# A change to a kernel

A Trainium2 kernel in raw Bass. Each change is traced through the code before it is run; then its result is given, and at the end why.

## The inputs

From the reference program:

~~~python
kernel_name = 'mk_cond_resid_d4_seqx_r4_8ca259'
~~~

The reference program's inputs, by name, type and shape:

~~~text
x: float32 [64, 64, 512]
itok_B_0_3: int32 [64]
itok_B_0_6: int32 [64]
itok_B_0_7: int32 [64]
itok_B_1_198: int32 [64]
L0_cond_W_base: float32 [512, 512]
L0_cond_Wt: float32 [512, 512]
L0_cond_A: float32 [4, 16, 512]
L0_cond_B_w: float32 [4, 512, 16]
L0_cond_Wp: float32 [512, 512]
L0_cond_scaling: float32 [4]
L1_cond_W: float32 [512, 512]
L1_cond_A: float32 [8, 16, 512]
L1_cond_Bm: float32 [8, 512, 16]
L1_cond_scalings: float32 [8]
L2_cond_weights: float32 [8, 64, 64]
L3_cond_weights: float32 [200, 64, 64]
~~~

## The kernel

This version passes the check below. Parts that the changes do not touch are left out, as marked.

~~~python
from contextlib import ExitStack
import concourse.bass as bass
from concourse import mybir
ALU = mybir.AluOpType
ACT = mybir.ActivationFunctionType
F32 = mybir.dt.float32
F32R = mybir.dt.float32r
I32 = mybir.dt.int32
PART = 128
BATCH = 64
SEQ = 64
D = 512
RANK = 16
E0 = 4
# ... lines 15 to 17 left out
KC = D // PART
PAIRS = BATCH * SEQ // PART
QUAD = 4
QUADS = PAIRS // QUAD
R0 = E0 * RANK
R1 = E1 * RANK
EF = E0 * E1
ZR = 4 * RANK
def wait(eng, sem, value):
    if not isinstance(value, int) or value > 0:
        eng.wait_ge(sem, value)
def build(nc, x, e0_ids, e1_ids, e2_ids, e3_ids, w_base, w_t, a0, b0, w_p, s0, w1, a1, b1, s1, w2, w3, out):
    ctx = ExitStack()
    with ctx:
        def sb(name, shape, dt=F32, of=ctx):
            return of.enter_context(nc.sbuf_tensor(name, shape, dt))
        def sem(name):
            return ctx.enter_context(nc.semaphore(name))
        v_table = nc.dram_tensor("v_table", [R0 + R1, D], F32, kind="Internal").ap()
        ident = sb("ident", [PART, PART])
        ident2 = sb("ident2", [PART, SEQ])
        fold = sb("fold", [PART, R0], F32R)
        owner = sb("owner", [PART, E1])
        owner0 = sb("owner0", [PART, E0])
        ids = sb("ids", [PART, 4, BATCH], I32)
        code_part = sb("code_part", [1, 3, BATCH], I32)
        ef_code = sb("ef_code", [1, PAIRS], I32)
        g_code = sb("g_code", [1, QUADS], I32)
        lane = sb("lane", [PART, PAIRS], I32)
        lane64 = sb("lane64", [PART, PAIRS], I32)
        w3_rows = sb("w3_rows", [PART, PAIRS], I32)
# ... lines 49 to 52 left out
        v_rows = sb("v_rows", [PART, 2, QUADS], I32)
        first = ExitStack()
        w1_sb = sb("w1_sb", [PART, KC, D], of=first)
        wp_sb = sb("wp_sb", [PART, KC, D], of=first)
        first.close()
        g01 = sb("g01", [PART, 2, KC, D], F32R)
        second = ExitStack()
        wb_sb = sb("wb_sb", [PART, KC, D], of=second)
        wt_sb = sb("wt_sb", [PART, KC, D], of=second)
        second.close()
        u_sel = [sb(f"u_sel{n}", [PART, KC, 2, ZR // 2]) for n in range(2)]
        v_sel = sb("v_sel", [PART, 2, D])
# ... lines 65 to 74 stand in the diff
        a1_sb = sb("a1_sb", [PART, D])
        b0_sb = sb("b0_sb", [PART, E0, KC, RANK])
        b1_sb = sb("b1_sb", [PART, E1, KC, RANK])
# ... lines 78 to 87 stand in the diff
        u0T = sb("u0T", [PART, D], F32R)
        gu1T = sb("gu1T", [PART, D])
        gu1 = sb("gu1", [PART, KC, E1, RANK])
        v1 = sb("v1", [PART, D])
        cross_all = sb("cross_all", [PART, E1, E0, RANK])
        cross = sb("cross", [PART, 2, EF * RANK], F32R)
        v0g1 = sb("v0g1", [R0, D])
        u_tab = sb("u_tab", [PART, KC, E0 + EF, RANK])
        w2T = sb("w2T", [PART, E2, SEQ])
        w3_all = sb("w3_all", [PART, PAIRS, SEQ])
# ... lines 98 to 100 left out
        x_raw = sb("x_raw", [PART, QUAD, D])
        z = sb("z", [PART, 2, SEQ])
        y_ps = ctx.enter_context(nc.psum_tensor("y_ps", [PART, 2, D], F32))
        o_ps = [ctx.enter_context(nc.psum_tensor(f"o_ps{n}", [PART, D], F32)) for n in range(QUAD)]
        z_ps = ctx.enter_context(nc.psum_tensor("z_ps", [PART, D], F32))
        p_ps = ctx.enter_context(nc.psum_tensor("p_ps", [PART, D], F32))
        bank = [y_ps[:, 0, :], p_ps[:, :], y_ps[:, 1, :], o_ps[2][:, :],
                o_ps[0][:, :], o_ps[1][:, :], z_ps[:, :], o_ps[3][:, :]]
        ones_set = sem("ones_set")
        ident_set = sem("ident_set")
        ident2_set = sem("ident2_set")
        ids_in, e3_in = sem("ids_in"), sem("e3_in")
        a1_in = sem("a1_in")
        w1_in = [sem(f"w1_in{k}") for k in range(KC)]
# ... lines 115 to 121 stand in the diff
        b_scaled = sem("b_scaled")
        w3_plus = sem("w3_plus")
        setup_ps = sem("setup_ps")
        setup_act = sem("setup_act")
        setup_dve = sem("setup_dve")
        table_out = sem("table_out")
        iota_set, code_step, code_set, rows_set = sem("iota_set"), sem("code_step"), sem("code_set"), sem("rows_set")
        v_rows_set = sem("v_rows_set")
        w2_placed = sem("w2_placed")
        p_done, p_set = sem("p_done"), sem("p_set")
        x_in = [sem(f"x_in{h}") for h in range(2)]
        y_done, yh_set, yl_set = sem("y_done"), sem("yh_set"), sem("yl_set")
        yf_set = sem("yf_set")
        u_placed = sem("u_placed")
        z_done, z_set = sem("z_done"), sem("z_set")
        v_in = sem("v_in")
        v_done = sem("v_done")
        o_done, o_set, o_set_dve = sem("o_done"), sem("o_set"), sem("o_set_dve")
        o_out = [sem(f"o_out{h}") for h in range(2)]
        x_rows = x.rearrange("(n b) s d -> n (b s) d", b=2).rearrange("n p d -> p n d")
# ... lines 142 to 157 stand in the diff
        DVE_DONE = {name: n + 1 for n, name in enumerate(DVE_STEPS)}
        place = {name: n for n, name in enumerate(ORDER)}
        def y_of(u):
            return y_ps[:, :, D // 2 * (u % 2):D // 2 * (u % 2) + D // 2].rearrange("p b (k t) -> p b k t", k=KC)
        def z_rows(u, b):
            at = SEQ // 2 * (2 * (u % 2) + (b + u // 2) % 2)
            return slice(at, at + SEQ // 2)
        def next_half(i, h):
            return i + (h + 1) // 2, (h + 1) % 2
        def bank_of(name):
            return bank[ORDER[name]]
        block = ctx.enter_context(nc.Block())
        @block.sync
        def _(sp):
            w1_rows = w1.rearrange("(c p) d -> p c d", p=PART)
            wb_rows = w_base.rearrange("(c p) d -> p c d", p=PART)
            wp_rows = w_p.rearrange("(c p) d -> p c d", p=PART)
            def load_wb(k):
                sp.dma_start(wb_sb[:, k, :], wb_rows[:, k, :]).then_inc(wb_in[k], 16)
            for c in range(KC):
                sp.dma_start(w1_sb[:, c, :], w1_rows[:, c, :]).then_inc(w1_in[c], 16)
            for k in range(2):
# ... lines 180 to 185 stand in the diff
            sp.dma_start(ids[:, 3, :], e3_ids.partition_broadcast(PART)).then_inc(e3_in, 16)
            sp.dma_start(a1_sb[:, :], a1.rearrange("f r d -> (f r) d")).then_inc(a1_in, 16)
# ... lines 188 to 200 stand in the diff
                sp.wait_ge(o_set_dve, 2 * i + h + 1)
                sp.dma_start(out_rows[:, bass.ds(QUAD * i + 2 * h, 2), :],
                             o_sb[:, 2 * h:2 * h + 2, :]).then_inc(o_out[h], 16)
            for h in range(2):
                load(0, h)
            sp.wait_ge(setup_act, ACT_DONE["v1"])
            sp.dma_start(v_table[R0:, :], v1[:, :]).then_inc(table_out, 16)
            sp.wait_ge(setup_act, ACT_DONE["v0g1"])
            sp.dma_start(v_table[0:R0, :], v0g1[:, :]).then_inc(table_out, 16)
# ... lines 210 to 217 left out
            with sp.Fori(1, QUADS - 2) as i:
                turn(i)
            turn(QUADS - 2, 1)
            turn(QUADS - 1, 0)
            for u in range(QUAD):
                store_last(u)
            for h in range(2):
                sp.wait_ge(o_out[h], 16 * (QUADS - 1) + 32)
        @block.gpsimd
        def _(pool):
            nc.gpsimd.memset(ident[:, :], 0.0).then_inc(ones_set, 1)
            nc.gpsimd.iota(lane[:, :], pattern=[[0, PAIRS]], base=0, channel_multiplier=1).then_inc(iota_set, 1)
# ... lines 230 to 233 left out
            nc.gpsimd.affine_select(out=owner[:, :], in_=owner[:, :], compare_op=ALU.is_ge, fill=0.0,
                                    base=0, pattern=[[-RANK, E1]], channel_multiplier=1).then_inc(ones_set, 1)
            pool.wait_ge(ones_set, 3)
            nc.gpsimd.affine_select(out=owner[:, :], in_=owner[:, :], compare_op=ALU.is_ge, fill=0.0,
                                    base=RANK - 1, pattern=[[RANK, E1]], channel_multiplier=-1).then_inc(ident_set, 1)
# ... lines 239 to 244 left out
            def fetch_v(i):
                wait(pool, v_done, 2 * QUAD * i)
                for h in range(2):
                    pool.indirect_dma_start(
                        out=v_sel[:, h, :], out_offset=None, in_=v_table,
                        in_offset=bass.IndirectOffsetOnAxis(ap=v_rows[:, h, i:i + 1], axis=0)
                    ).then_inc(v_in, 16)
            def place_u(i, u):
                code = pool.value_load(ef_code[0:1, bass.ds(QUAD * i + u, 1)], min_val=0, max_val=(E0 * E1) ** 2 - 1)
                for b in range(2):
                    for part, e in ((0, (code >> (5 * b)) & (E0 - 1)), (1, ((code >> (5 * b)) & (EF - 1)) + E0)):
                        nc.gpsimd.tensor_copy(
                            u_sel[u % 2][:, :, b, RANK * part:RANK * part + RANK],
# ... lines 258 to 263 left out
            for c in range(KC):
                pool.wait_ge(w1_in[c], 16)
                blk = w1_sb[:, c, PART * c:PART * c + PART]
                nc.gpsimd.tensor_tensor(blk, blk, ident[:, :], ALU.add).then_inc(w1_plus, 1)
            for k in range(2):
                plus_wb(k)
            for k in range(2, KC):
# ... lines 271 to 281 stand in the diff
            pool.wait_ge(setup_dve, DVE_DONE["up_3"])
            for u in range(2):
                place_u(0, u)
            pool.wait_ge(table_out, 32)
            pool.wait_ge(v_rows_set, 4)
            fetch_v(0)
            for i in range(QUADS):
                for h in range(2):
                    to, part = next_half(i, h)
                    if to < QUADS:
# ... lines 292 to 294 left out
                        for u in range(2 * part, 2 * part + 2):
                            place_u(to, u)
                    if h == 0 and i < QUADS - 2:
                        pool.wait_ge(w3_plus, i + 2)
                        gather_w3(range(QUAD * (i + 2), QUAD * (i + 3)))
        @block.scalar
        def _(act):
            def read(name, dst, src):
                act.wait_ge(setup_ps, place[name] + 1)
# ... lines 304 to 315 stand in the diff
            def read_g1(k):
                read(f"g1_{k}", g1[:, 0, k, :], bank_of(f"g1_{k}"))
            for k in range(2):
                read_g1(k)
# ... lines 320 to 336 stand in the diff
                 bank_of("v1").rearrange("p (s n) -> p s n", s=KC))
            read("gu1T", gu1T[:, :], bank_of("gu1T"))
# ... lines 339 to 345 stand in the diff
                wait(act, o_done, QUAD * (i - 1) + u + 1)
                nc.scalar.activation(yy[u][:, :, 0, :], y_all[u % 2][:, :, :], ACT.Copy).then_inc(yh_set, 1)
            def copy_p(i):
                act.wait_ge(p_done, 2 * QUAD * (i + 1))
                wait(act, y_done, QUAD * i)
                nc.scalar.activation(p_now[:, :, :], p_ps[:, 0:QUAD * SEQ].rearrange("p (n d) -> p n d", d=SEQ),
                                     ACT.Copy).then_inc(p_set, 1)
            def copy_z(i, h):
# ... lines 354 to 361 stand in the diff
                if not first:
# ... lines 363 to 372 stand in the diff
                 bank_of("u0")[:, 0:KC * R0].rearrange("p (k r) -> p k r", k=KC))
            copy_p(0)
            high_y(0, 0)
            for t in range(KC):
                read(f"g01_{t}", g01[:, 0, t, :], bank_of(f"g01_{t}"))
                if t == 0:
                    high_y(0, 1)
            turn(0, first=True)
            with act.Fori(1, QUADS - 1) as i:
                turn(i)
            for u in (0, 2):
                copy_out(QUADS - 2, u)
            copy_z(QUADS - 1, 0)
            for u in range(2, QUAD):
# ... lines 387 to 393 stand in the diff
                steps[0] += 1
                ins.then_inc(code_step, 1)
                dve.wait_ge(code_step, steps[0])
            steps = [0]
            def find_w3_rows():
                dve.wait_ge(e3_in, 16)
                dve.wait_ge(iota_set, 1)
                for b in range(2):
                    half = slice(SEQ * b, SEQ * b + SEQ)
                    link(nc.vector.tensor_scalar(lane64[half, :], lane[half, :], float(-SEQ * b), None, ALU.add))
                    last = nc.vector.scalar_tensor_tensor(
                        out=w3_rows[half, :], in0=ids[half, 3, :].rearrange("p (j b) -> p b j", b=2)[:, b],
# ... lines 406 to 409 left out
            def find_row_shift():
# ... lines 411 to 414 left out
                for g in range(4):
                    rows = slice(2 * RANK * g, 2 * RANK * g + 2 * RANK)
                    link(nc.vector.scalar_tensor_tensor(
                        out=row_shift[rows, :], in0=is_e[rows, :], scalar=float(RANK - R0), in1=lane[rows, 0:1],
                        op0=ALU.mult, op1=ALU.add))
                    link(nc.vector.tensor_scalar(row_shift[rows, :], row_shift[rows, :],
                                                 float(R0 - RANK - 2 * RANK * g), None, ALU.add))
            def find_v_rows():
                link(nc.vector.tensor_tensor(ef_ids[:, 0, :], ids[:, 0, :], ids[:, 1, :], ALU.subtract))
                link(nc.vector.tensor_tensor(ef_ids[:, 1, :], ef_ids[:, 0, :],
                                             is_e[:, :].to_broadcast([PART, BATCH]), ALU.mult))
                link(nc.vector.tensor_tensor(ef_ids[:, 2, :], ef_ids[:, 1, :], ids[:, 1, :], ALU.add))
                for g in range(4):
                    rows = slice(2 * RANK * g, 2 * RANK * g + 2 * RANK)
                    step = 5 - 2 * (g % 2)
                    pick = ef_ids[rows, 2, :].rearrange("p (i c) -> p c i", i=QUADS)[:, g:g + step + 1:step]
                    nc.vector.scalar_tensor_tensor(
                        out=v_rows[rows, :, :], in0=pick, scalar=float(RANK),
                        in1=row_shift[rows, :].unsqueeze(2).to_broadcast([2 * RANK, 2, QUADS]),
                        op0=ALU.mult, op1=ALU.add).then_inc(v_rows_set, 1)
            def scale(n, b_in, b_sb, b_by, s_sb):
                dve.wait_ge(b_in, 32)
                nc.vector.tensor_tensor(b_by[:, :, :, :].rearrange("p s e r -> p e s r"), b_sb[:, :, :, :],
                                        s_sb[:, :].unsqueeze(2).unsqueeze(3).to_broadcast([PART, n, KC, RANK]),
                                        ALU.mult).then_inc(b_scaled, 1)
            def read(name, dst, src, in1, op):
                dve.wait_ge(setup_ps, place[name] + 1)
                nc.vector.tensor_tensor(dst, src, in1, op).then_inc(setup_dve, 1)
            def low(dst, src, high, ready):
                dve.wait_ge(setup_act, ACT_DONE[ready])
                nc.vector.tensor_tensor(dst, src, high.bitcast(F32), ALU.subtract).then_inc(setup_dve, 1)
            def read_low(name, dst, src, high):
                dve.wait_ge(setup_act, ACT_DONE[name])
                read(name, dst, src, high.bitcast(F32), ALU.subtract)
            def low_wb(k):
                low(wb[:, 1, k, :], wb_sb[:, k, :], wb[:, 0, k, :], f"wb_high_{k}")
            def low_g1(k):
                read_low(f"g1_{k}", g1[:, 1, k, :], bank_of(f"g1_{k}"), g1[:, 0, k, :])
# ... lines 453 to 455 left out
                nc.vector.tensor_copy(ident2[half, :], ident[half, half]).then_inc(ident2_set, 1)
                nc.vector.tensor_copy(fold[half, :], ident[half, half]).then_inc(ident2_set, 1)
            nc.vector.tensor_tensor(owner0[:, :], owner[:, 0:E0], owner[:, E0:], ALU.add).then_inc(ident2_set, 1)
            find_row_shift()
            for k in range(2):
                low_g1(k)
                low_wb(k)
# ... lines 463 to 474 stand in the diff
            w2_bank = bank_of("w2T")[0:SEQ, :].rearrange("p (g c) -> p g c", c=SEQ)
# ... lines 476 to 483 stand in the diff
            link(nc.vector.scalar_tensor_tensor(out=code_part[:, 0, :], in0=ids[0:1, 1, :], scalar=float(E0),
                                                in1=ids[0:1, 0, :], op0=ALU.mult, op1=ALU.add))
            ef = code_part[:, 0, :].rearrange("p (j b) -> p b j", b=2)
            link(nc.vector.scalar_tensor_tensor(out=ef_code[:, :], in0=ef[:, 1], scalar=float(E0 * E1),
                                                in1=ef[:, 0], op0=ALU.mult, op1=ALU.add))
            src, step_of = ids[0:1, 2, :], float(E2)
            for to in (code_part[:, 1, 0:BATCH // 2], code_part[:, 2, 0:BATCH // 4], g_code[:, :]):
                two = src.rearrange("p (j b) -> p b j", b=2)
                last = nc.vector.scalar_tensor_tensor(out=to, in0=two[:, 1], scalar=step_of, in1=two[:, 0],
                                                      op0=ALU.mult, op1=ALU.add)
                src, step_of = to, step_of * step_of
                if to.shape[1] > QUADS:
# ... lines 496 to 499 left out
            read("cross", cross_all[:, :, :, :],
                 bank_of("cross")[:, 0:R1].rearrange("p (f r) -> p f r", r=RANK)
                 .unsqueeze(2).to_broadcast([PART, E1, E0, RANK]),
                 owner0[:, :].unsqueeze(1).unsqueeze(3).to_broadcast([PART, E1, E0, RANK]), ALU.mult)
            low(cross[:, 1, :], cross_all[:, :, :, :].rearrange("p f e r -> p (f e r)"), cross[:, 0, :], "cross_high")
# ... lines 505 to 510 left out
            def low_y(i, u):
                dve.wait_ge(yh_set, QUAD * i + u + 1)
                wait(dve, o_done, QUAD * (i - 1) + u + 1)
                nc.vector.tensor_tensor(yy[u][:, :, 1, :], y_all[u % 2][:, :, :],
                                        yy[u][:, :, 0, :].bitcast(F32), ALU.subtract).then_inc(yl_set, 1)
# ... lines 516 to 524 left out
                return dve.value_load(g_code[0:1, bass.ds(i, 1)], min_val=0, max_val=E2 ** (2 * QUAD) - 1)
            def place_w2(i):
                wait(dve, p_done, 2 * QUAD * i)
                code = load_g(i)
                for u in range(QUAD):
                    for b in range(2):
                        g = (code >> (3 * (2 * u + b))) & (E2 - 1)
                        rows = slice(SEQ * b, SEQ * b + SEQ)
# ... lines 533 to 540 stand in the diff
                for u in range(2 * h, 2 * h + 2):
                    copy_y(i, u)
                for u in range(2 * h, 2 * h + 2):
                    low_y(i, u)
            def turn(i, first=False, ahead=True, more=True):
                if not first:
                    for u in (1, 3):
                        copy_out(i - 1, u)
                pass_y(i, 1)
                if ahead:
                    place_w2(i + 2)
                if more:
                    pass_y(i + 1, 0)
                if ahead:
                    add_w3(i + 2)
            add_w3(0)
# ... lines 557 to 563 stand in the diff
                     bank_of(f"up_{k}").rearrange("p (f e r) -> p f e r", f=E1, e=E0),
                     gu1[:, k, :, :].unsqueeze(2).to_broadcast([PART, E1, E0, RANK]), ALU.add)
            def low_g01(t):
                read_low(f"g01_{t}", g01[:, 1, t, :], bank_of(f"g01_{t}"), g01[:, 0, t, :])
            place_w2(1)
            add_w3(1)
            for u in range(2):
                copy_y(0, u)
            low_y(0, 0)
            low_g01(0)
            low_y(0, 1)
            for t in range(1, KC):
                low_g01(t)
            turn(0, first=True)
            with dve.Fori(1, QUADS - 2) as i:
# ... lines 579 to 586 stand in the diff
                last = None
                for before in list(ORDER)[:place[name]]:
                    if ORDER[before] == ORDER[name]:
                        last = before
                if last in ACT_DONE:
                    pe.wait_ge(setup_act, ACT_DONE[last])
                if last in DVE_DONE:
                    pe.wait_ge(setup_dve, DVE_DONE[last])
            def mm(dst, lhsT, rhs, start, stop):
                return nc.tensor.matmul(dst, lhsT, rhs, start=start, stop=stop)
            def product(dst, lhsT, rhs, chunks=KC):
                for k in range(chunks):
                    for a, b in ((0, 0), (0, 1), (1, 0)):
                        last = mm(dst, lhsT(a, k), rhs(b, k), k == 0 and a == b == 0, k == chunks - 1 and a == 1)
                return last
            def flip(name, src, chunks, rows=PART):
                for k in range(chunks):
# ... lines 604 to 615 stand in the diff
                for _ in range(count):
                    nc.tensor.transpose(o_ps[3][:, 0:PART], ident[:, :], ident[:, :])
            pe.wait_ge(ident_set, 1)
            keep_warm(16)
            for c in range(KC):
                pe.wait_ge(w1_plus, c + 1)
                for k in range(KC):
                    last = nc.tensor.transpose(bank_of(f"g1_{k}")[:, PART * c:PART * c + PART],
                                               w1_sb[:, c, PART * k:PART * k + PART], ident[:, :])
                    if c == KC - 1:
                        last.then_inc(setup_ps, 1)
            g01_step(0)
            g01_step(1)
            for s in range(KC):
                free_bank(f"wpT_{s}")
                for h in range(2):
                    pe.wait_ge(wp_in[h], 16)
                    for o in range(2 * h, 2 * h + 2):
                        last = nc.tensor.transpose(bank_of(f"wpT_{s}")[:, PART * o:PART * o + PART],
                                                   wp_sb[:, o, s::KC], ident[:, :])
                last.then_inc(setup_ps, 1)
            pe.wait_ge(a1_in, 16)
            free_bank("a1T")
            flip("a1T", a1_sb, KC)
            pe.wait_ge(w2_in, 16)
            free_bank("w2T")
            for n in range(E2 // 2):
                last = nc.tensor.transpose(bank_of("w2T")[0:SEQ, PART * n:PART * n + PART],
                                           w2_sb[:, n, :], ident[:, :])
            last.then_inc(setup_ps, 1)
# ... lines 646 to 658 stand in the diff
            flip("v0T", v0, KC, R0)
            free_bank("v1")
            pe.wait_ge(b_scaled, 2)
            for s in range(KC):
                last = nc.tensor.transpose(bank_of("v1")[:, PART * s:PART * s + PART],
                                           b1_by[:, s, :, :].rearrange("p e r -> p (e r)"), ident[:, :])
            last.then_inc(setup_ps, 1)
            free_bank("gu1T")
            pe.wait_ge(setup_dve, DVE_DONE["a1T"])
            product(bank_of("gu1T"), lambda a, k: a1T[:, a, k, :], lambda b, k: wb[:, b, k, :]).then_inc(setup_ps, 1)
            free_bank("cross")
            pe.wait_ge(setup_dve, DVE_DONE["v0T"])
            product(bank_of("cross")[:, 0:R1], lambda a, k: v0T[:, a, k, :, :].rearrange("p t r -> p (t r)"),
                    lambda b, k: a1T[:, b, k, :]).then_inc(setup_ps, 1)
            free_bank("v0g1")
# ... lines 674 to 684 stand in the diff
                wait(pe, p_set, i)
            def token_mix(i):
                for u in range(QUAD):
                    for b in range(2):
                        rows = slice(SEQ * b, SEQ * b + SEQ)
                        mm(p_ps[rows, SEQ * u:SEQ * u + SEQ], w2_sel[rows, u, :], w3_now[rows, u, :],
                           True, True).then_inc(p_done, 1)
            def mix_ready(i, h):
                pe.wait_ge(x_in[h], 16 * (i + 1))
                pe.wait_ge(p_set, i + 1)
            def mix(h):
                for u in range(2 * h, 2 * h + 2):
                    for k in range(KC):
                        for half in range(2):
                            to = slice(SEQ * half, SEQ * half + SEQ)
                            col = D // 2 * (u % 2) + SEQ * k
                            d = PART * k + SEQ * half
                            for b in range(2):
                                rows = slice(SEQ * b, SEQ * b + SEQ)
# ... lines 704 to 729 stand in the diff
                wait(pe, z_set, 2 * i + h)
            def reduce(h):
                for k in range(KC):
                    for u in range(2 * h, 2 * h + 2):
                        for b in range(2):
                            done = mm(z_ps[z_rows(u, b), 0:SEQ], u_sel[u % 2][:, k, b, :],
                                      y_all[u % 2][:, k, SEQ * b:SEQ * b + SEQ], k == 0, k == KC - 1)
                done.then_inc(z_done, 1)
            def turn(i, first=False, last=False):
                reduce_ready(i, 0)
                if not first and not last:
                    token_ready(i + 1)
# ... lines 742 to 767 stand in the diff
            free_bank("u0")
            pe.wait_ge(setup_dve, DVE_DONE["u0T"])
            pe.wait_ge(ident2_set, 5)
            for k in range(KC):
                last = mm(bank_of("u0")[:, R0 * k:R0 * k + R0], u0T[:, PART * k:PART * k + PART], fold[:, :], True, True)
            last.then_inc(setup_ps, 1)
            pe.wait_ge(setup_dve, DVE_DONE["cross_low"])
            for k in range(KC):
                free_bank(f"up_{k}")
                for b in range(2):
                    last = mm(bank_of(f"up_{k}"), u0T[:, PART * k:PART * k + PART], cross[:, b, :], b == 0, b == 1)
                last.then_inc(setup_ps, 1)
            pe.wait_ge(setup_dve, DVE_DONE["up_0"])
            token_ready(0)
            token_mix(0)
            g01_step(2)
            pe.wait_ge(setup_dve, DVE_DONE["up_3"])
            mix_ready(0, 0)
            mix(0)
            g01_step(3)
            turn(0, first=True)
            with pe.Fori(1, QUADS - 1) as i:
                turn(i)
            turn(QUADS - 1, last=True)
# ... lines 792 to 794 left out
def kernel(**inputs):
# ... lines 796 to 805 left out
    args.append(nc.dram_tensor("out_dram", (BATCH, SEQ, D), F32, kind="ExternalOutput").ap())
# ... lines 807 to 809 left out
~~~

## The check

Each version is built for the chip and then run in the instruction-level simulator with its race detector on. The run must end, and the outputs must be finite and agree with the reference within bounds. A version can fail by a data race, a semaphore race, a deadlock, NaN or inf, wrong values, a read of memory that it has not written, or a refusal by the build. The simulator fills memory that was never written with NaN and refuses most reads of bytes that still belong to an earlier tile.

## Change 1, to the kernel above

~~~diff
--- before.py
+++ after.py
@@ -65,10 +65,9 @@
         o_sb = sb("o_sb", [PART, QUAD, D])
         y_all = [sb(f"y_all{n}", [PART, KC, PART]) for n in range(2)]
         third = ExitStack()
-        wpT = sb("wpT", [PART, 2, KC, D], F32R, of=third)
+        wpT = sb("wpT", [PART, KC, D], of=third)
         third.close()
         yy = [sb(f"yy{u}", [PART, KC, 2, PART], F32R) for u in range(QUAD)]
-        wt = sb("wt", [PART, 2, KC, D], F32R)
         wb = sb("wb", [PART, 2, KC, D], F32R)
         g1 = sb("g1", [PART, 2, KC, D], F32R)
         a0_sb = sb("a0_sb", [R0, D])
@@ -78,10 +77,9 @@
         s0_sb = sb("s0_sb", [PART, E0])
         s1_sb = sb("s1_sb", [PART, E1])
         w2_sb = sb("w2_sb", [PART, E2 // 2, SEQ])
-        b0_by = sb("b0_by", [PART, 2, KC, E0, RANK], F32R)
         b0_now = sb("b0_now", [PART, KC, E0, RANK])
         b1_by = sb("b1_by", [PART, KC, E1, RANK])
-        a0T = sb("a0T", [PART, 2, KC, R0], F32R)
+        a0T = sb("a0T", [PART, KC, R0])
         a1T = sb("a1T", [PART, 2, KC, R1], F32R)
         v0 = sb("v0", [R0, D])
         v0T = sb("v0T", [PART, 2, KC, 2, R0], F32R)
@@ -115,7 +113,6 @@
         wb_in = [sem(f"wb_in{k}") for k in range(KC)]
         a0_in, wt_in = sem("a0_in"), sem("wt_in")
         wp_in = [sem(f"wp_in{h}") for h in range(2)]
-        wt_split = sem("wt_split")
         b0_in, b1_in, w2_in = sem("b0_in"), sem("b1_in"), sem("w2_in")
         w3_in = [sem(f"w3_in{n}") for n in range(3)]
         w1_plus, wb_plus = sem("w1_plus"), sem("wb_plus")
@@ -142,16 +139,16 @@
         out_rows = out.rearrange("(n b) s d -> n (b s) d", b=2).rearrange("n p d -> p n d")
         w3_flat = w3.rearrange("e c d -> (e c) d")
         ORDER = {"g1_0": 0, "g1_1": 1, "g1_2": 2, "g1_3": 6, "wpT_0": 0, "wpT_1": 1, "wpT_2": 2, "wpT_3": 6,
-                 "a1T": 0, "w2T": 1, "a0T": 2, "v0": 6, "v0T": 0, "v1": 1, "gu1T": 2, "cross": 6,
-                 "v0g1": 0, "u0T": 1, "gu1": 0, "u0": 6, "up_0": 1, "up_1": 6, "up_2": 2, "up_3": 0,
+                 "a1T": 0, "w2T": 1, "a0T": 2, "u0T": 6, "v0T": 0, "v1": 1, "gu1T": 2, "cross": 6,
+                 "v0g1": 0, "gu1": 2, "u0": 6, "up_0": 1, "up_1": 0, "up_2": 2, "up_3": 6,
                  "g01_0": 4, "g01_1": 5, "g01_2": 3, "g01_3": 7}
-        ACT_STEPS = ["g1_0", "wb_high_0", "g1_1", "wb_high_1", "g1_2", "g1_3", "b0_high", "wb_high_2", "wb_high_3",
-                     "wpT_0", "wpT_1", "wpT_2", "wpT_3", "a1T", "a0T", "wt_high", "v0", "v0T", "v1",
-                     "gu1T", "cross_high", "v0g1", "u0T", "gu1", "u0",
+        ACT_STEPS = ["g1_0", "wb_high_0", "g1_1", "wb_high_1", "g1_2", "g1_3", "wb_high_2", "wb_high_3",
+                     "wpT_0", "wpT_2", "a1T", "v0", "u0T", "v0T", "v1",
+                     "gu1T", "cross_high", "v0g1", "gu1", "u0",
                      "g01_0", "g01_1", "g01_2", "g01_3"]
-        DVE_STEPS = ["g1_0", "wb_low_0", "g1_1", "wb_low_1", "g1_2", "g1_3", "b0_low", "wb_low_2", "wb_low_3",
-                     "wpT_0", "wpT_1", "wpT_2", "wpT_3", "a1T", "w2T_0", "w2T", "a0T",
-                     "v0T", "cross", "cross_low", "u0T",
+        DVE_STEPS = ["g1_0", "wb_low_0", "g1_1", "wb_low_1", "g1_2", "g1_3", "wb_low_2", "wb_low_3",
+                     "wpT_1", "wpT_3", "a1T", "w2T_0", "w2T", "a0T",
+                     "u0T", "v0T", "cross", "cross_low",
                      "up_0", "up_1", "up_2", "up_3",
                      "g01_0", "g01_1", "g01_2", "g01_3"]
         ACT_DONE = {name: n + 1 for n, name in enumerate(ACT_STEPS)}
@@ -180,6 +177,7 @@
                 load_wb(k)
             for h in range(2):
                 sp.dma_start(wp_sb[:, 2 * h:2 * h + 2, :], wp_rows[:, 2 * h:2 * h + 2, :]).then_inc(wp_in[h], 16)
+            sp.dma_start(s0_sb[:, :], s0.partition_broadcast(PART)).then_inc(b0_in, 16)
             sp.dma_start(b0_sb[:, :, :, :], b0.rearrange("e (p s) r -> p e s r", s=KC)).then_inc(b0_in, 16)
             for k in range(2, KC):
                 load_wb(k)
@@ -188,13 +186,20 @@
             sp.dma_start(wt_sb[:, :, :], w_t.rearrange("(c p) d -> p c d", p=PART)).then_inc(wt_in, 16)
             sp.dma_start(w2_sb[:, :, :], w2.rearrange("(n g) c d -> (g c) n d", g=2)).then_inc(w2_in, 16)
             sp.dma_start(a0_sb[:, :], a0.rearrange("e r d -> (e r) d")).then_inc(a0_in, 16)
+            sp.dma_start(s1_sb[:, :], s1.partition_broadcast(PART)).then_inc(b1_in, 16)
             sp.dma_start(b1_sb[:, :, :, :], b1.rearrange("e (p s) r -> p e s r", s=KC)).then_inc(b1_in, 16)
+            for n, t in enumerate((e0_ids, e1_ids, e2_ids)):
+                rows = PART if n < 2 else 1
+                sp.dma_start(ids[0:rows, n, :], t.partition_broadcast(rows)).then_inc(ids_in, 16)
             def load(i, h):
                 wait(sp, y_done, QUAD * (i - 1) + 2 * h + 2)
                 sp.dma_start(x_raw[:, 2 * h:2 * h + 2, :],
                              x_rows[:, bass.ds(QUAD * i + 2 * h, 2), :]).then_inc(x_in[h], 16)
             def store_last(u):
-                sp.wait_ge(o_set if u % 2 == 0 else o_set_dve, 2 * (QUADS - 1) + u // 2 + 1)
+                if u == 1:
+                    sp.wait_ge(o_set_dve, 2 * (QUADS - 1) + 1)
+                else:
+                    sp.wait_ge(o_set, 2 * (QUADS - 1) + (u + 1) // 2 + 1)
                 sp.dma_start(out_rows[:, PAIRS - QUAD + u, :], o_sb[:, u, :]).then_inc(o_out[u // 2], 16)
             def store(i, h):
                 sp.wait_ge(o_set, 2 * i + h + 1)
@@ -271,11 +276,7 @@
                 plus_wb(k)
             pool.wait_ge(rows_set, 1)
             gather_w3(range(0, QUAD))
-            pool.wait_ge(setup_act, ACT_DONE["wt_high"])
-            nc.gpsimd.tensor_tensor(wt[:, 1, :, :], wt_sb[:, :, :], wt[:, 0, :, :].bitcast(F32),
-                                    ALU.subtract).then_inc(wt_split, 1)
             gather_w3(range(QUAD, 2 * QUAD))
-            pool.wait_ge(wt_split, 1)
             pool.wait_ge(setup_dve, DVE_DONE["wb_low_3"])
             pool.wait_ge(code_set, 1)
             pool.wait_ge(setup_act, ACT_DONE["u0"])
@@ -304,12 +305,6 @@
                 nc.scalar.activation(dst, src, ACT.Copy).then_inc(setup_act, 1)
             def high(dst, src):
                 nc.scalar.activation(dst, src, ACT.Copy).then_inc(setup_act, 1)
-            sc = nc.scalar
-            sc.dma_start(s0_sb[:, :], s0.partition_broadcast(PART)).then_inc(b0_in, 16)
-            sc.dma_start(s1_sb[:, :], s1.partition_broadcast(PART)).then_inc(b1_in, 16)
-            for n, t in enumerate((e0_ids, e1_ids, e2_ids)):
-                rows = PART if n < 2 else 1
-                sc.dma_start(ids[0:rows, n, :], t.partition_broadcast(rows)).then_inc(ids_in, 16)
             def high_wb(k):
                 act.wait_ge(wb_plus, k + 1)
                 high(wb[:, 0, k, :], wb_sb[:, k, :])
@@ -320,17 +315,13 @@
                 high_wb(k)
             for k in range(2, KC):
                 read_g1(k)
-            act.wait_ge(b_scaled, 1)
-            high(b0_by[:, 0, :, :, :], b0_now[:, :, :, :])
             for k in range(2, KC):
                 high_wb(k)
-            for s in range(KC):
-                read(f"wpT_{s}", wpT[:, 0, s, :], bank_of(f"wpT_{s}"))
+            for s in range(0, KC, 2):
+                read(f"wpT_{s}", wpT[:, s, :], bank_of(f"wpT_{s}"))
             read("a1T", a1T[:, 0, :, :].rearrange("p k r -> p (k r)"), bank_of("a1T"))
-            read("a0T", a0T[:, 0, :, :].rearrange("p k r -> p (k r)"), bank_of("a0T")[:, 0:KC * R0])
-            act.wait_ge(wt_in, 16)
-            high(wt[:, 0, :, :], wt_sb[:, :, :])
-            read("v0", v0[:, :], bank_of("v0")[0:R0, :])
+            read("u0T", v0[:, :], bank_of("u0T")[0:R0, :])
+            read("u0T", u0T[R0:, :], bank_of("u0T")[R0:, :])
             read("v0T", v0T[:, 0, :, :, :], bank_of("v0T")[:, 0:KC * R0].rearrange("p (k r) -> p k r", k=KC)
                  .unsqueeze(2).to_broadcast([PART, KC, 2, R0]))
             read("v1", v1[:, :].rearrange("p (n s) -> p s n", s=KC),
@@ -339,7 +330,6 @@
             act.wait_ge(setup_dve, DVE_DONE["cross"])
             high(cross[:, 0, :], cross_all[:, :, :, :].rearrange("p f e r -> p (f e r)"))
             read("v0g1", v0g1[:, :], bank_of("v0g1")[0:R0, :])
-            read("u0T", u0T[0:R0, :], bank_of("u0T")[0:R0, :])
             read("gu1", gu1[:, :, :, :].rearrange("p k f r -> p (k f r)"), bank_of("gu1"))
             def high_y(i, u):
                 act.wait_ge(yf_set, QUAD * i + u + 1)
@@ -354,8 +344,8 @@
                 act.wait_ge(z_done, 2 * i + h + 1)
                 wait(act, v_done, 2 * QUAD * i)
                 nc.scalar.activation(z[:, h, :], z_ps[:, 0:SEQ], ACT.Copy).then_inc(z_set, 1)
-            def copy_out(i, u, done=2 * QUAD):
-                act.wait_ge(v_done, 2 * QUAD * i + done)
+            def copy_out(i, u):
+                act.wait_ge(v_done, 2 * QUAD * (i + 1))
                 wait(act, o_out[u // 2], 16 * i)
                 nc.scalar.activation(o_sb[:, u, :], o_ps[u][:, :], ACT.Copy).then_inc(o_set, 1)
             def turn(i, first=False):
@@ -363,10 +353,13 @@
                     for u in (0, 2):
                         copy_out(i - 1, u)
                 copy_z(i, 0)
-                copy_p(i + 1)
+                if not first:
+                    copy_p(i + 1)
                 for u in range(2, QUAD):
                     high_y(i, u)
                 copy_z(i, 1)
+                if first:
+                    copy_p(1)
                 for u in range(2):
                     high_y(i + 1, u)
             read("u0", u_tab[:, :, 0:E0, :].rearrange("p k e r -> p k (e r)"),
@@ -387,7 +380,10 @@
                 high_y(QUADS - 1, u)
             copy_z(QUADS - 1, 1)
             for u in (0, 2):
-                copy_out(QUADS - 1, u, QUAD if u < 2 else 2 * QUAD)
+                copy_out(QUADS - 1, u)
+            act.wait_ge(o_done, PAIRS)
+            act.wait_ge(o_out[1], 16 * (QUADS - 1))
+            nc.scalar.activation(o_sb[:, QUAD - 1, :], o_ps[QUAD - 1][:, :], ACT.Copy).then_inc(o_set, 1)
         @block.vector
         def _(dve):
             def link(ins):
@@ -463,12 +459,14 @@
             for k in range(2, KC):
                 low_g1(k)
             scale(E0, b0_in, b0_sb, b0_now, s0_sb)
-            low(b0_by[:, 1, :, :, :], b0_now[:, :, :, :], b0_by[:, 0, :, :, :], "b0_high")
             for k in range(2, KC):
                 low_wb(k)
             find_w3_rows()
-            for s in range(KC):
-                read_low(f"wpT_{s}", wpT[:, 1, s, :], bank_of(f"wpT_{s}"), wpT[:, 0, s, :])
+            def copy(name, dst, src):
+                dve.wait_ge(setup_ps, place[name] + 1)
+                nc.vector.tensor_copy(dst, src).then_inc(setup_dve, 1)
+            for s in range(1, KC, 2):
+                copy(f"wpT_{s}", wpT[:, s, :], bank_of(f"wpT_{s}"))
             read_low("a1T", a1T[:, 1, :, :].rearrange("p k r -> p (k r)"), bank_of("a1T"),
                      a1T[:, 0, :, :].rearrange("p k r -> p (k r)"))
             scale(E1, b1_in, b1_sb, b1_by, s1_sb)
@@ -476,8 +474,8 @@
             eye = ident[0:SEQ, 0:SEQ].unsqueeze(1).to_broadcast([SEQ, E2, SEQ])
             for b in range(2):
                 read("w2T", w2T[SEQ * b:SEQ * b + SEQ, :, :], w2_bank, eye, ALU.add)
-            read_low("a0T", a0T[:, 1, :, :].rearrange("p k r -> p (k r)"), bank_of("a0T")[:, 0:KC * R0],
-                     a0T[:, 0, :, :].rearrange("p k r -> p (k r)"))
+            copy("a0T", a0T[:, :, :].rearrange("p k r -> p (k r)"), bank_of("a0T")[:, 0:KC * R0])
+            read_low("u0T", u0T[0:R0, :], bank_of("u0T")[R0:, :], u0T[R0:, :])
             read_low("v0T", v0T[:, 1, :, :, :], bank_of("v0T")[:, 0:KC * R0].rearrange("p (k r) -> p k r", k=KC)
                      .unsqueeze(2).to_broadcast([PART, KC, 2, R0]), v0T[:, 0, :, :, :])
             dve.wait_ge(ids_in, 48)
@@ -533,8 +531,8 @@
                         nc.vector.tensor_copy(w2_sel[rows, u, :],
                                               w2T[rows, bass.ds(g, 1), :].rearrange("p a c -> p (a c)")
                                               ).then_inc(w2_placed, 1)
-            def copy_out(i, u, done=2 * QUAD):
-                dve.wait_ge(v_done, 2 * QUAD * i + done)
+            def copy_out(i, u):
+                dve.wait_ge(v_done, 2 * QUAD * (i + 1))
                 wait(dve, o_out[u // 2], 16 * i)
                 nc.vector.tensor_copy(o_sb[:, u, :], o_ps[u][:, :]).then_inc(o_set_dve, 1)
             def pass_y(i, h):
@@ -557,7 +555,6 @@
             dve.wait_ge(setup_dve, DVE_DONE["w2T"])
             dve.wait_ge(code_set, 1)
             place_w2(0)
-            read_low("u0T", u0T[R0:, :], bank_of("u0T")[0:R0, :], u0T[0:R0, :])
             dve.wait_ge(setup_act, ACT_DONE["gu1"])
             for k in range(KC):
                 read(f"up_{k}", u_tab[:, k, E0:, :].rearrange("p (f e) r -> p f e r", f=E1),
@@ -579,8 +576,7 @@
                 turn(i)
             turn(QUADS - 2, ahead=False)
             turn(QUADS - 1, ahead=False, more=False)
-            for u in (1, 3):
-                copy_out(QUADS - 1, u, 2 * (u + 1))
+            copy_out(QUADS - 1, 1)
         @block.tensor
         def _(pe):
             def free_bank(name):
@@ -604,12 +600,19 @@
                     last = nc.tensor.transpose(bank_of(name)[:, rows * k:rows * k + rows],
                                                src[:, PART * k:PART * k + PART], ident[0:rows, 0:rows])
                 last.then_inc(setup_ps, 1)
+            def g01_part(k, t, parts):
+                for a, b in parts:
+                    last = mm(bank_of(f"g01_{t}"), wb[:, a, k, PART * t:PART * t + PART], g1[:, b, k, :],
+                              k == 0 and a == b == 0, k == KC - 1 and a == 1)
+                return last
             def g01_step(k):
+                if k == 0:
+                    pe.wait_ge(setup_act, ACT_DONE["wb_high_0"])
+                    for t in range(KC):
+                        g01_part(0, t, ((0, 0),))
                 pe.wait_ge(setup_dve, max(DVE_DONE[f"g1_{k}"], DVE_DONE[f"wb_low_{k}"]))
                 for t in range(KC):
-                    for a, b in ((0, 0), (0, 1), (1, 0)):
-                        last = mm(bank_of(f"g01_{t}"), wb[:, a, k, PART * t:PART * t + PART], g1[:, b, k, :],
-                                  k == 0 and a == b == 0, k == KC - 1 and a == 1)
+                    last = g01_part(k, t, ((0, 1), (1, 0)) if k == 0 else ((0, 0), (0, 1), (1, 0)))
                     if k == KC - 1:
                         last.then_inc(setup_ps, 1)
             def keep_warm(count):
@@ -646,13 +649,15 @@
             pe.wait_ge(a0_in, 16)
             free_bank("a0T")
             flip("a0T", a0_sb, KC, R0)
-            free_bank("v0")
-            pe.wait_ge(setup_dve, DVE_DONE["b0_low"])
+            free_bank("u0T")
+            pe.wait_ge(b_scaled, 1)
+            pe.wait_ge(setup_dve, DVE_DONE["a0T"])
+            pe.wait_ge(setup_act, ACT_DONE["wpT_2"])
+            pe.wait_ge(wt_in, 16)
             for s in range(KC):
-                pe.wait_ge(setup_dve, DVE_DONE[f"wpT_{s}"])
-                for a, b in ((0, 0), (0, 1), (1, 0)):
-                    last = mm(bank_of("v0")[0:R0, :], b0_by[:, a, s, :, :].rearrange("p e r -> p (e r)"),
-                              wpT[:, b, s, :], s == 0 and a == b == 0, s == KC - 1 and a == 1)
+                mm(bank_of("u0T")[0:R0, :], b0_now[:, s, :, :].rearrange("p e r -> p (e r)"), wpT[:, s, :],
+                   s == 0, s == KC - 1)
+                last = mm(bank_of("u0T")[R0:, :], a0T[:, s, :], wt_sb[:, s, :], s == 0, s == KC - 1)
             last.then_inc(setup_ps, 1)
             free_bank("v0T")
             pe.wait_ge(setup_act, ACT_DONE["v0"])
@@ -674,11 +679,6 @@
             pe.wait_ge(setup_dve, DVE_DONE["g1_3"])
             product(bank_of("v0g1")[0:R0, :], lambda a, k: v0T[:, a, k, 0, :],
                     lambda b, k: g1[:, b, k, :]).then_inc(setup_ps, 1)
-            free_bank("u0T")
-            pe.wait_ge(setup_dve, DVE_DONE["a0T"])
-            pe.wait_ge(wt_split, 1)
-            product(bank_of("u0T")[0:R0, :], lambda a, k: a0T[:, a, k, :],
-                    lambda b, k: wt[:, b, k, :]).then_inc(setup_ps, 1)
             def token_ready(i):
                 pe.wait_ge(w2_placed, 2 * QUAD * (i + 1))
                 pe.wait_ge(w3_plus, i + 1)
@@ -704,26 +704,31 @@
                                 last = mm(y_ps[to, b, col:col + SEQ], x_raw[rows, u, d:d + SEQ], p_now[rows, u, :],
                                           True, True)
                     last.then_inc(y_done, 1)
-            def apply(i, u, ready=None, first=False):
+            def bank_free(i, u):
                 wait(pe, o_set if u % 2 == 0 else o_set_dve, 2 * (i - 1) + u // 2 + 1)
+            def apply(i, u, ready=None, first=False, behind_v=False):
+                if not behind_v:
+                    bank_free(i, u)
                 pe.wait_ge(yl_set, QUAD * i + u + 1)
                 for k in range(KC):
                     if first:
                         pe.wait_ge(setup_dve, DVE_DONE[f"g01_{k}"])
-                    mm(o_ps[u][:, :], yy[u][:, k, 0, :], g01[:, 0, k, :], k == 0, False)
+                    mm(o_ps[u][:, :], yy[u][:, k, 0, :], g01[:, 0, k, :], k == 0 and not behind_v, False)
                     mm(o_ps[u][:, :], yy[u][:, k, 0, :], g01[:, 1, k, :], False, False)
                     if k == KC - 1 and ready is not None:
                         ready()
-                    last = mm(o_ps[u][:, :], yy[u][:, k, 1, :], g01[:, 0, k, :], False, False)
+                    last = mm(o_ps[u][:, :], yy[u][:, k, 1, :], g01[:, 0, k, :], False, behind_v and k == KC - 1)
                 last.then_inc(o_done, 1)
             def close_ready(i, h):
                 pe.wait_ge(z_set, 2 * i + h + 1)
                 pe.wait_ge(v_in, 16 * 2 * (i + 1))
-            def close(us):
-                for u in us:
+            def close(last=False):
+                for u in range(QUAD):
+                    opens = last and u == QUAD - 1
                     for b in range(2):
                         rows, to = z_rows(u, b), slice(SEQ * b, SEQ * b + SEQ)
-                        mm(o_ps[u][to, :], z[rows, u // 2, :], v_sel[rows, u // 2, :], False, True).then_inc(v_done, 1)
+                        mm(o_ps[u][to, :], z[rows, u // 2, :], v_sel[rows, u // 2, :],
+                           opens, not opens).then_inc(v_done, 1)
             def reduce_ready(i, h):
                 pe.wait_ge(yf_set, QUAD * i + 2 * h + 2)
                 pe.wait_ge(u_placed, 4 * (QUAD * i + 2 * h + 2))
@@ -742,26 +747,27 @@
                 reduce(0)
                 if not first and not last:
                     token_mix(i + 1)
-                def next_ready():
-                    mix_ready(i, 1)
-                    if first:
-                        token_ready(1)
-                apply(i, 0, next_ready, first)
+                apply(i, 0, lambda: mix_ready(i, 1), first)
                 mix(1)
+                apply(i, 1)
+                reduce_ready(i, 1)
+                if first:
+                    token_ready(1)
+                reduce(1)
                 if first:
                     token_mix(1)
-                apply(i, 1, (lambda: close_ready(i, 0)) if last else None)
                 if last:
-                    close(range(0, 2))
-                reduce_ready(i, 1)
-                if not last:
-                    mix_ready(i + 1, 0)
-                reduce(1)
-                if not last:
+                    def v_ready():
+                        bank_free(i, QUAD - 1)
+                        close_ready(i, 1)
+                    apply(i, 2, v_ready)
+                    close(last=True)
+                    apply(i, 3, behind_v=True)
+                else:
+                    apply(i, 2, lambda: mix_ready(i + 1, 0))
                     mix(0)
-                apply(i, 2)
-                apply(i, 3, lambda: close_ready(i, 1))
-                close(range(2 if last else 0, QUAD))
+                    apply(i, 3, lambda: close_ready(i, 1))
+                    close()
             free_bank("gu1")
             pe.wait_ge(setup_act, ACT_DONE["gu1T"])
             flip("gu1", gu1T, KC)
~~~

### Trace

1. Hunks in order.
- Tiles: `wpT` halves and becomes F32; `wt` and `b0_by` go; `a0T` halves and becomes F32.
- `wt_split` goes.
- `ORDER`, `ACT_STEPS`, `DVE_STEPS`: `v0` is folded into `u0T` on bank 6, `gu1`, `up_1` and `up_3` move banks, and steps are dropped or moved.
- SP: takes the `s0`, `s1` and id loads; `store_last` gets new counts.
- Pool: drops the `wt` split.
- ACT: reads `wpT_0`, `wpT_2`, `v0` and the high half of `u0T`; later `copy_p(1)` in turn 0; a final copy of `o_ps[3]`.
- DVE: copies `wpT_1`, `wpT_3`, `a0T`; makes the low half of `u0T`; only `copy_out(7, 1)` at the end.
- PE: `g01_step(0)` split; one combined fp32 block for v0 and u0T; turn reordered; in the last turn close comes before `apply(7,3)`.

2. Step counts. ACT issues g1_0, wb_high_0, g1_1, wb_high_1, g1_2, g1_3, wb_high_2, wb_high_3 (8), wpT_0 9, wpT_2 10, a1T 11, v0 12, u0T 13, v0T 14, v1 15, gu1T 16, cross_high 17, v0g1 18, gu1 19, u0 20, g01 to 24. The code calls match, the two `read("u0T", ...)` being steps 12 and 13. DVE: eight, wpT_1 9, wpT_3 10, a1T 11, w2T 12 and 13, a0T 14, u0T 15, v0T 16, cross 17, cross_low 18, up 19 to 22, g01 to 26. This matches too. PE increments `setup_ps` once per ORDER name, with u0T twelfth and v0T thirteenth, in the order issued.

3. Banks. Does each reuse wait for the last reader? wpT_3 to u0T (bank 6): DVE 10. u0T to cross: ACT 13 and DVE 15. cross to u0: DVE 17. u0 to up_3: ACT 20. a0T to gu1T (bank 2): DVE 14. gu1T to gu1: ACT 16. gu1 to up_2: ACT 19. v0g1 to up_1 (bank 0): ACT 18. v1 to up_0 (bank 1): ACT 15. `free_bank` emits each. Then `token_mix(0)` writes bank 1 after up_0, and `mix(0)` writes banks 0 and 2, and later `reduce` bank 6, after up_3. Closed.

4. The combined block. v0 goes to partitions 0-63 and u0T to 64-127 of bank 6, with alternating groups that both use start. Does one start clear the other's bits? The Trainium skill's PSUM page puts the zero region at the bank times the 32-partition quadrants written, so quadrants 0-1 and 2-3 are separate. Closed. Operands: `b0_now`, `wpT`, `a0T`, `wt_sb` are all F32, 128 partitions, at most 64 columns stationary, 512 moving: one bank. Writers: `b_scaled` 1 covers `b0_now`; DVE 14 covers a0T, wpT_1 and wpT_3; ACT 10 covers wpT_0 and wpT_2; `wt_in` 16 covers the DMA.

5. u0T readers. ACT writes `u0T[R0:, :]` as high; DVE `read_low` waits ACT 13 and reads bank rows 64+ and `u0T[R0:]`, both inputs starting at partition 64, and writes rows 0-63. Both readers of bank 6 are ordered. Does swapping high and low matter? `fold` holds an identity in each half and v0T is duplicated over `t`, so cross has equal halves under `owner0`, which sums both owner halves; the sum is symmetric. PE's wait on DVE 15 carries ACT 13 as well.

6. Overlays. From the base of `second`: wb_sb 0-8 KiB, wt_sb 8-16 KiB; over them u_sel 0-2, v_sel 2-6, o_sb 6-14, y_all[0] 14-16. Could a new tile be written while PE still reads wt_sb? y_all[0] is written after `y_done` from `mix(0)`, which PE issues after the block; matmuls complete in program order. o_sb waits `v_done`. u_sel waits ACT u0 and DVE wb_low_3, so dropping `wt_split` there leaves wb_sb covered. wpT is 8 KiB under yy[0] and yy[1]; `high_y(0,0)` comes after ACT's wait on `setup_ps` 19. Closed. SBUF use shrinks.

7. Loads on SP. `b0_in` reaches 32 with s0 and b0, `b1_in` 32, `ids_in` 48; none has a wait in front. The first SP wait, ACT v1, comes later, so no cycle.

8. `g01_step(0)`: the (0,0) products need g1 high 0 (ACT 1) and wb high 0 (ACT 2); the wait is on 2. Each bank starts once; the later (0,1) and (1,0) evaluate start False. k=3 stops and increments four times.

9. Turn 0. PE: reduce(0), apply(0,0), mix(1) (`y_done` 4), apply(0,1), reduce_ready(0,1) (yf 4, z_set 1), token_ready(1) (p_set 1), reduce(1), token_mix(1) (`p_done` 16), apply(0,2) waiting p_set 2. ACT: copy_z(0,0), high_y 2 and 3, copy_z(0,1) after reduce(1), copy_p(1) after `p_done` 16. Does DVE block? place_w2(2) waits `p_done` 16, after copy_y of 2 and 3 and their low parts, so PE gets its yf 4 first. No cycle; p_now is overwritten only after `y_done` 4.

10. Middle turn, i=3. token_ready(4) waits p_set 4, then token_mix(4); copy_p(4) waits `p_done` 40 and `y_done` 16, met by mix(1) of turn 3. mix(0) for turn 4 now sits after apply(3,2); reduce_ready(3,1) waited yf 16, so y_ps has been read. It waits p_set 5, which copy_p(4) gives. ACT's high_y(4,0) waits `o_done` 13, already issued. The DVE order agrees. The remaining waits of copy_y are in left-out lines; the printed order gives PE nothing circular.

11. Last turn, i=7. apply(7,2) ends with bank_free(7,3): `o_set_dve` 14, given by copy_out(6,3), which DVE runs at the head of turn 7. close_ready: z_set 16, from copy_z(7,1) after reduce(1); v_in 256 = 8 × 32. close for u=3 has start=True on rows 0-63, then on 64-127: different quadrants, together covering all 128 partitions × 512 columns. apply(7,3) then never starts, so it adds. Its sum equals the old one. `v_done` reaches 64, `o_done` 32.

12. Final copies. ACT and DVE copy o_ps[0], [2] and [1] at `v_done` 64; PE is then in bank o_ps[3] only. ACT copies o_ps[3] after `o_done` 32, the last matmul of that bank. Counts: `o_set` 15, 16, 17 and `o_set_dve` 15; store_last asks 15, 15, 16, 17 for u = 0 to 3. o_sb[3]'s old store is covered by `o_out[1]` 112. Could store_last(2) satisfy that wait falsely? It is issued only after copy_out(7,2), which itself waited 112. The final SP wait is 7×16+32 = 144, equal to the stores made.

13. Weighing. No fault was found. The riskiest new accesses are the opening of o_ps[3] by the half-height v products before apply(7,3), closed by `bank_free(i, QUAD - 1)` and the per-quadrant start, and the shared bank 6 block, closed by both ACT 13 and DVE 15 in `free_bank("cross")`. A remaining doubt is the left-out waits of copy_y and place_u. The forecast is a pass.

Verdict before the run: it passes the check (chance of passing: 88 in 100).

### Result

The version passed the check. It also gave the right result on a Trainium2 chip.

## Why change 1 passed

A near version failed with a data race:

~~~text
PsumBankConflict: PSUM bank conflict (core 0): DVE READ(o_ps3) and the earlier Activation READ(o_ps3) both use PSUM bank 5, partitions 0-31, and nothing orders them: the earlier instruction is Activation instruction #97 and engine DVE is only synchronized with Activation instructions through #94.
Prior Instruction I-2181 : ACT Activation wait:S[o_done]>=32 out=[dt.float32@o_sb_set+1536:[[2048, 128], [1, 256]]] in=[dt.float32@o_ps3_set:[[512, 128], [1, 256]], 0, 1, 0] func=ActivationFunctionType.Copy  update:S[o_set]++1
[cut]
~~~

From that version to this one:

~~~diff
--- before.py
+++ after.py
@@ -197,8 +197,8 @@
                              x_rows[:, bass.ds(QUAD * i + 2 * h, 2), :]).then_inc(x_in[h], 16)
             def store_last(u):
-                if u % 2 == 0 or u == QUAD - 1:
+                if u == 1:
+                    sp.wait_ge(o_set_dve, 2 * (QUADS - 1) + 1)
+                else:
                     sp.wait_ge(o_set, 2 * (QUADS - 1) + (u + 1) // 2 + 1)
-                if u % 2 == 1:
-                    sp.wait_ge(o_set_dve, 2 * (QUADS - 1) + u // 2 + 1)
                 sp.dma_start(out_rows[:, PAIRS - QUAD + u, :], o_sb[:, u, :]).then_inc(o_out[u // 2], 16)
             def store(i, h):
@@ -383,5 +383,6 @@
                 copy_out(QUADS - 1, u)
             act.wait_ge(o_done, PAIRS)
-            nc.scalar.activation(o_sb[:, QUAD - 1, 0:D // 2], o_ps[QUAD - 1][:, 0:D // 2], ACT.Copy).then_inc(o_set, 1)
+            act.wait_ge(o_out[1], 16 * (QUADS - 1))
+            nc.scalar.activation(o_sb[:, QUAD - 1, :], o_ps[QUAD - 1][:, :], ACT.Copy).then_inc(o_set, 1)
         @block.vector
         def _(dve):
@@ -577,7 +578,4 @@
             turn(QUADS - 1, ahead=False, more=False)
             copy_out(QUADS - 1, 1)
-            dve.wait_ge(o_done, PAIRS)
-            dve.wait_ge(o_out[1], 16 * (QUADS - 1))
-            nc.vector.tensor_copy(o_sb[:, QUAD - 1, D // 2:], o_ps[QUAD - 1][:, D // 2:]).then_inc(o_set_dve, 1)
         @block.tensor
         def _(pe):
~~~

The new end of the kernel moves the copy of `o_ps[QUAD - 1]` behind `apply(i, 3, behind_v=True)`. The easiest place to break is who reads that bank once `o_done` reaches 32.

The rule is in the message and in the Trainium skill's PSUM page: two engines must not touch one bank and 32-partition quadrant unordered. Reads against reads count, and so do disjoint columns.

In the near version, ACT copied columns `0:D // 2` and DVE columns `D // 2:`. Each waited for `o_done` at `PAIRS`, which orders both after PE but not against each other. The message names this pair: the DVE read of `o_ps3` and the ACT read waiting `S[o_done]>=32`, with DVE synchronised only through ACT #94 and the read at #97.

Here ACT alone copies `o_ps[QUAD - 1][:, :]`, and DVE ends with `copy_out(QUADS - 1, 1)`, on another bank. The counts follow: `o_set` ends at 17 and `o_set_dve` at 15. `store_last` asks 15, 15, 16, 17 for u = 0 to 3. `act.wait_ge(o_out[1], 16 * (QUADS - 1))` waits for 112.

The opening v products are safe too: `bank_free(i, QUAD - 1)` waits for `o_set_dve` 14, and the two starts fall in separate quadrants.

The trace in hindsight. The forecast was right. Step 12 decided it: it gives `o_ps[3]` one reader, ACT after `o_done` 32, and recounts the store waits to 17 and 15. Step 11 closes the other half, the start flags and the 14, 16 and 256 waits. Step 12 does not state that a second reader of the bank would itself be a conflict, which the near version's run shows. Steps 6, 9 and 10 lean on left-out lines for the waits in `copy_y`; step 13 says so. The pass settles that doubt for the simulator, and the chip run gave the right result.

To carry over. When the last copy out of a PSUM bank is moved or split, check that one engine alone reads each bank and quadrant, or that a semaphore orders the readers; a shared wait on the matmul does not. Then recount the store waits for the engine that now makes the copy.
